# A change to a kernel

A Trainium2 kernel in raw Bass. Each change is traced through the code before it is run; then its result is given, and at the end why.

## The kernel

This version passes the check below. Parts that the changes do not touch are left out, as marked.

~~~python
from contextlib import ExitStack
import numpy as np
import concourse.bass as bass
from concourse import mybir
ALU = mybir.AluOpType
ACT = mybir.ActivationFunctionType
F32 = mybir.dt.float32
F16 = mybir.dt.float16
I32 = mybir.dt.int32
AX_X = mybir.AxisListType.X
P = 128
B = 8
S = 512
D = 512
NT = S // P
NK = D // P
KEYS = 120
EPS = 1e-5
WS = 64.0
LOWEST = -3.4028234663852886e38
H = 16
HD0 = D // H
HG = 4
NG = H // HG
STEPS = NT * NG
SLOTS = STEPS + 10
TOP = max(1, int(KEYS * 0.1))
EXP0 = float(1.0 / np.sqrt(np.float32(HD0))) / (WS * WS)
F = 2048
NM = F // P
PRO = 6
STATIONS = PRO + SLOTS
HD = 64
R = 64
KVC = 128
QC = 192
QR = QC - P
LOOKBACK = 2
# ... lines 39 to 44 stand in the diff
        self.sem = ctx.enter_context(nc.semaphore(name))
        self.per = per
    def at(self, b, n):
        return b * self.per + (n + 1)
class Chain:
    def __init__(self, sem):
        self.sem, self.n = sem, 0
    def add(self, ins):
        self.n += 1
        ins.then_inc(self.sem, 1)
        return self.n
def prime(eng, signals):
    for s in signals:
        eng.sem_inc(s.sem, 1)
# ... lines 59 to 65 stand in the diff
        sem = lambda name: ctx.enter_context(nc.semaphore(name))
        sig = lambda name, per: Signal(nc, ctx, name, per)
        wq = [sb(f"wq{h}", [P, NK, D], F16) for h in "hl"]
        wk = [sb(f"wk{h}", [P, NK, D], F16) for h in "hl"]
        wv = [sb(f"wv{h}", [P, NK, D], F16) for h in "hl"]
        wo = [sb(f"wo{h}", [P, NK, D], F16) for h in "hl"]
        ident = sb("ident", [P, P])
        gates = sb("gates", [P, 4])
        gt = sb("gt", [P, 4])
        gs = sb("gs", [P, 4])
        bq = sb("bq", [P, NG])
        bk = sb("bk", [P, NG])
        bv = sb("bv", [P, D])
        gbo = sb("gbo", [P, D])
        half = sb("half", [P, 1])
        xin = sb("xin", [P, NT, D])
        xr = sb("xr", [P, NT, D])
        xb = sb("xb", [P, NT, D])
        xn = [sb(f"xn{i}", [P, D]) for i in range(2)]
# ... lines 85 to 88 left out
        xta = [sb(f"xta{h}", [P, NK, S], F16) for h in "hl"]
        xtb = [sb(f"xtb{h}", [P, NK, S], F16) for h in "hl"]
        cx = sb("cx", [P, D])
        cxt = [sb(f"cxt{h}", [P, NK, KEYS], F16) for h in "hl"]
# ... lines 93 to 123 stand in the diff
        s_wlo = sem("s_wlo")
        s_id0 = sem("s_id0")
        s_setup = sem("s_setup")
        s_tanh = sem("s_tanh")
        s_bias = sem("s_bias")
        ld_x, ld_c, ld_b = sem("ld_x"), sem("ld_c"), sem("ld_b")
        ld_w1 = [sem("ld_w10"), sem("ld_w11")]
        ld_w2 = [sem("ld_w20"), sem("ld_w21")]
        cxt_ps, k_ps, v_ps = sig("cxt_ps", 1), sig("k_ps", 1), sig("v_ps", 1)
        xt_ps, q_ps, s_ps, pt_ps = sig("xt_ps", 2 * NT), sig("q_ps", NG), sig("s_ps", STEPS), sig("pt_ps", STEPS)
        o_ps, ao_ps, y_ps = sig("o_ps", STEPS), sig("ao_ps", NT), sig("y_ps", NT)
# ... lines 135 to 149 stand in the diff
        mid_v = io["mid"].rearrange("b (t p) d -> b p t d", p=P)
        STAGED = [(io["L0_xattn_Wk"], wk), (io["L0_xattn_Wv"], wv), (io["L0_xattn_Wq"], wq), (io["L0_xattn_Wo"], wo)]
        four = lambda ap: ap.rearrange("p (k n) -> p k n", k=4)
        def turns(eng, turn):
# ... lines 154 to 158 left out
        def _(sp):
            for n, (src, _) in enumerate(STAGED):
                if n >= 2:
                    sp.wait_ge(s_wlo, n - 1)
                sp.dma_start(four(wstage[n % 2]), src.rearrange("(k p) n -> p k n", p=P)).then_inc(s_w[n % 2], 16)
            def turn(b, c):
                if b is not None:
                    wait(sp, res1, b, 0)
# ... lines 167 to 175 stand in the diff
                            wait(sp, w1_lo, c, max(m - 1, 0))
                            sp.dma_start(w1r[m % 2][:], io["w1"][c, m]).then_inc(ld_w1[m % 2], 16)
                        if m >= 2:
                            wait(sp, w2_lo, c, max(m - 3, 0))
                            sp.dma_start(w2r[m % 2][:], io["w2"][c, m - 2]).then_inc(ld_w2[m % 2], 16)
# ... lines 181 to 187 stand in the diff
            pool.dma_start(bq[:], io["L0_xattn_bq"]).then_inc(s_const, 16)
            pool.dma_start(bk[:], io["L0_xattn_bk"]).then_inc(s_const, 16)
            nc.gpsimd.memset(ident[:], 0.0).then_inc(s_id0, 1)
            nc.gpsimd.memset(kb[0][:], 0.0).then_inc(s_id0, 1)
# ... lines 192 to 196 left out
            pool.wait_ge(s_bias, 4)
            def turn(b, c):
                def power(n):
                    wait(pool, var_done, b, n + 1)
                    nc.gpsimd.tensor_tensor(rstd[:, n:n + 1], vare[:, n:n + 1], half[:], ALU.pow).then_inc(rstd_done.sem, 1)
                if b is not None:
                    for t in range(NT):
                        power(t)
                    wait(pool, xn_done, b, NT)
                    nc.gpsimd.tensor_tensor(xin[:], xin[:], gbo[:].unsqueeze(1).to_broadcast([P, NT, D]), ALU.add)\
                        .then_inc(xa_done.sem, 1)
                if c is not None:
                    pool.wait_ge(ld_b, c * 32 + 32)
                    nc.gpsimd.tensor_tensor(gb2[:], gb2[:], gt[:, 2:3].to_broadcast([P, D]), ALU.mult).then_inc(gb2_done.sem, 1)
                    wait(pool, gb2_done, c, 1)
                    wait(pool, res1, c, NT)
# ... lines 213 to 234 stand in the diff
            for n, (_, w) in enumerate(STAGED):
                act.wait_ge(s_w[n % 2], 16 * (n // 2 + 1))
                nc.scalar.activation(w[0][:].rearrange("p k n -> p (k n)"), wstage[n % 2], ACT.Copy, scale=WS).then_inc(s_whi, 1)
            def turn(b, c):
                def x_high(n):
# ... lines 240 to 242 left out
                    if n == NT and c is not None:
                        wait(act, h_ps, c, NM)
                    nc.scalar.activation(xt[0][:, :, t * P:(t + 1) * P], four(bT[u % 2][:]), ACT.Copy).then_inc(x_hi.sem, 1)
                def q_high(g):
                    wait(act, q_ps, b, g + 1)
                    nc.scalar.activation(qt[0][:, g, :], bQ[g % 2][:], ACT.Identity, bias=bq[:, g:g + 1]).then_inc(q_hi.sem, 1)
                def w1_high(m):
                    act.wait_ge(ld_w1[m % 2], c * (16 * NM // 2) + 16 * (m // 2 + 1))
                    if m >= 2:
                        wait(act, h_ps, c, m - 1)
                    nc.scalar.activation(w1x[m % 2][0][:], w1r[m % 2][:], ACT.Copy, scale=WS).then_inc(w1_hi.sem, 1)
                def attention(k):
                    s = k - PRO
                    if k == 0:
                        wait(act, cxt_ps, b, 1)
                        nc.scalar.activation(cxt[0][:], four(bT[0][:, 0:NK * KEYS]), ACT.Copy).then_inc(cx_hi.sem, 1)
                    if k == 1:
                        wait(act, k_full, b, 1)
                        for j in range(HG):
                            r = slice(j * HD0, (j + 1) * HD0)
                            ins = nc.scalar.activation(kb[0][r, :, j, :], kf[r, :, :], ACT.Copy)
                        ins.then_inc(k_hi.sem, 1)
                    if k in (2, 3):
                        x_high(2 * k - 4)
                        x_high(2 * k - 3)
                    if k in (4, 5):
                        q_high(2 * k - 8)
# ... lines 270 to 278 stand in the diff
                        nc.scalar.activation(e[:], e[:], ACT.Exp, scale=EXP0).then_inc(e_done.sem, 1)
                    if 2 <= s < STEPS + 2:
                        i = s - 2
                        wait(act, pt_ps, b, i + 1)
                        if i >= 2:
                            wait(act, o_ps, b, i - 1)
                        nc.scalar.activation(pt[i % 2][0:KEYS], four(bP[0:KEYS, :]), ACT.Copy).then_inc(pt_copy.sem, 1)
                    if s % 4 == 0 and 0 <= (s - 8) // 4 < NT:
                        t = (s - 8) // 4
                        wait(act, ao_ps, b, t + 1)
                        if t:
                            wait(act, y_ps, b, t)
                        nc.scalar.activation(aot[0][:], four(bT[0][:]), ACT.Copy).then_inc(ao_hi.sem, 1)
# ... lines 292 to 312 stand in the diff
                    if c is not None:
                        mlp(k)
                if c is not None:
                    wait(act, res2, c, NT)
                    act.dma_start(mid_v[c], xb[:]).then_inc(x_out.sem, 16)
# ... lines 318 to 320 left out
        def _(pe):
            prime(pe, [cxt_ps, k_ps, v_ps, xt_ps, q_ps, s_ps, pt_ps, o_ps, ao_ps, y_ps, h_ps, z_ps])
            mm = nc.tensor.matmul
            def product(out, lhs, rhs, k, n):
                mm(out, lhs(0), rhs(0), start=(k == 0), stop=False)
                mm(out, lhs(0), rhs(1), start=False, stop=False)
                return mm(out, lhs(1), rhs(0), start=False, stop=(k == n - 1))
            pe.wait_ge(s_setup, 1)
            pe.wait_ge(s_bias, 4)
            pe.wait_ge(s_wlo, len(STAGED))
            def turn(b, c):
                def x_transpose(n):
# ... lines 333 to 336 left out
                    elif n >= 2:
# ... lines 338 to 341 left out
                def queries(g):
# ... lines 343 to 345 left out
                    elif g == 1:
# ... lines 347 to 349 left out
                    for k in range(NK):
                        ins = product(bQ[g % 2][:], lambda h: wq[h][:, k, g * P:(g + 1) * P], lambda h: xta[h][:, k, :], k, NK)
                    ins.then_inc(q_ps.sem, 1)
                def attention(k_):
                    s = k_ - PRO
                    if k_ == 0:
                        pe.wait_ge(ld_c, b * 16 + 16)
# ... lines 357 to 359 left out
                        ins.then_inc(cxt_ps.sem, 1)
# ... lines 361 to 376 left out
                    if 0 <= s < STEPS:
# ... lines 378 to 381 left out
                        else:
                            wait(pe, s_copy, b, s)
                        product(bS[:, 0:HG * KEYS], lambda h: qt[h][:, g, t * P:(t + 1) * P],
                                lambda h: kb[h][:, g].rearrange("p h n -> p (h n)"), 0, 1).then_inc(s_ps.sem, 1)
                    if 2 <= s < STEPS + 2:
                        i = s - 2
                        wait(pe, p_done, b, i + 1)
                        if i:
                            wait(pe, pt_copy, b, i)
                        for j in range(HG):
                            ins = nc.tensor.transpose(bP[0:KEYS, j * P:(j + 1) * P], pr[i % 2][:, j, :], ident[:])
                        ins.then_inc(pt_ps.sem, 1)
                    if 3 <= s < STEPS + 3:
                        i = s - 3
                        t, g = i // NG, i % NG
                        wait(pe, pt_copy, b, i + 1)
                        if g == 0 and t:
                            wait(pe, o_norm, b, t)
# ... lines 400 to 404 left out
                    if s % 4 == 0 and 0 <= (s - 8) // 4 < NT:
                        t = (s - 8) // 4
                        wait(pe, o_norm, b, t + 1)
                        if t == 0:
                            wait(pe, x_lo, b, NT)
                        else:
                            wait(pe, ao_lo, b, t)
                        for k in range(NK):
                            ins = nc.tensor.transpose(bT[0][:, k * P:(k + 1) * P], ao[:, k * P:(k + 1) * P], ident[:])
                        ins.then_inc(ao_ps.sem, 1)
                    if s % 4 == 1 and 0 <= (s - 9) // 4 < NT:
                        t = (s - 9) // 4
                        wait(pe, ao_lo, b, t + 1)
                        if t:
                            wait(pe, res1, b, t)
                        for k in range(NK):
                            ins = product(bY[:], lambda h: aot[h][:, k, :], lambda h: wo[h][:, k, :], k, NK)
                        ins.then_inc(y_ps.sem, 1)
                    if s % 4 == 0 and 0 <= (s - 12) // 4 < NT:
                        x_transpose(NT + (s - 12) // 4)
                def mlp(m):
                    if m < NM:
# ... lines 427 to 447 stand in the diff
                    if b is not None:
                        attention(k)
                    if c is not None:
                        mlp(k)
            turns(pe, turn)
        @block.vector
        def _(dve):
# ... lines 455 to 466 stand in the diff
                vec.scalar_tensor_tensor(w[1][:].rearrange("p k n -> p (k n)"), wstage[n % 2], WS,
                                         w[0][:].rearrange("p k n -> p (k n)"), ALU.mult, ALU.subtract).then_inc(s_wlo, 1)
            dve.wait_ge(s_bias, 4)
            dve.wait_ge(s_setup, 1)
            def turn(b, c):
                chain.n = 0
                def after(n):
                    wait(dve, dv, b, n)
                def hold(s_, n):
                    wait(dve, s_, b, n)
                    dve.nop(nofuse=True)
                def stats(n, src):
                    i = chain.add(vec.bn_stats(stat[:, n, :], src))
                    hold(dv, i)
                    i = chain.add(vec.bn_aggr(mean[:, n, :], stat[:, n, :]))
                    after(i)
                    vec.tensor_scalar(vare[:, n:n + 1], mean[:, n, 1:2], EPS, None, ALU.add).then_inc(var_done.sem, 1)
                def normalise(n, src):
                    wait(dve, rstd_done, b, n + 1)
                    if n >= 2:
                        wait(dve, xt_ps, b, n - 1)
                    vec.tensor_scalar(xn[n % 2][:], src, mean[:, n, 0:1], rstd[:, n:n + 1], ALU.subtract, ALU.mult)\
                        .then_inc(xn_done.sem, 1)
                def x_low(n):
                    t, u = n % NT, (1 + n if n < NT else 1)
                    xt = xta if n < NT else xtb
                    wait(dve, x_hi, b, n + 1)
                    vec.tensor_tensor(xt[1][:, :, t * P:(t + 1) * P], four(bT[u % 2][:]), xt[0][:, :, t * P:(t + 1) * P],
                                      ALU.subtract).then_inc(x_lo.sem, 1)
                def q_low(g):
                    wait(dve, q_hi, b, g + 1)
                    vec.scalar_tensor_tensor(qt[1][:, g, :], bQ[g % 2][:], bq[:, g:g + 1], qt[0][:, g, :], ALU.add,
                                             ALU.subtract).then_inc(q_lo.sem, 1)
                def attention(k):
                    s = k - PRO
                    if k == 0:
                        dve.wait_ge(ld_x, b * 16 + 16)
                        for t in range(NT):
                            stats(t, xin[:, t, :])
                        wait(dve, cx_hi, b, 1)
                        vec.tensor_tensor(cxt[1][:], four(bT[0][:, 0:NK * KEYS]), cxt[0][:], ALU.subtract).then_inc(cx_lo.sem, 1)
                        for t in range(2):
                            normalise(t, xin[:, t, :])
                    if k == 1:
                        wait(dve, k_ps, b, 1)
                        vec.tensor_tensor(kf[:], four(bS[:, 0:NG * KEYS]), bk[:].unsqueeze(2).to_broadcast([P, NG, KEYS]), ALU.add)\
                            .then_inc(k_full.sem, 1)
                        wait(dve, v_ps, b, 1)
                        vec.scalar_tensor_tensor(v[0:KEYS, :], bY[0:KEYS, :], 1 / WS, bv[0:KEYS, :], ALU.mult, ALU.add)\
                            .then_inc(v_done.sem, 1)
                        wait(dve, k_hi, b, 1)
                        for j in range(HG):
                            r = slice(j * HD0, (j + 1) * HD0)
                            ins = vec.tensor_tensor(kb[1][r, :, j, :], kf[r, :, :], kb[0][r, :, j, :], ALU.subtract)
# ... lines 521 to 525 left out
                                normalise(t + 2, xin[:, t + 2, :])
                    if k in (4, 5):
                        q_low(2 * k - 8)
                        q_low(2 * k - 7)
                    if 0 <= s < STEPS:
# ... lines 531 to 546 stand in the diff
                        t, g = i // NG, i % NG
                        wait(dve, e_done, b, i + 1)
                        wait(dve, top_done, b, i + 1)
                        if i >= 2:
# ... lines 551 to 558 stand in the diff
                        t = (s - 7) // 4
                        wait(dve, p_done, b, NG * (t + 1))
                        i = chain.add(vec.reciprocal(rinv[:, t, :], rsum[:, t, :]))
                        after(i)
# ... lines 563 to 568 stand in the diff
                    if s % 4 == 0 and 0 <= (s - 8) // 4 < NT:
                        t = (s - 8) // 4
                        wait(dve, ao_hi, b, t + 1)
                        vec.tensor_tensor(aot[1][:], four(bT[0][:]), aot[0][:], ALU.subtract).then_inc(ao_lo.sem, 1)
                    if s % 4 == 2 and 0 <= (s - 10) // 4 < NT:
                        t = (s - 10) // 4
                        wait(dve, y_ps, b, t + 1)
                        if t == 0:
                            wait(dve, xa_done, b, 1)
                            wait(dve, xb_done, b, 0)
                        vec.scalar_tensor_tensor(xr[:, t, :], bY[:], gs[:, 0:1], xin[:, t, :], ALU.mult, ALU.add)\
                            .then_inc(res1.sem, 1)
                        wait(dve, res1, b, t + 1)
# ... lines 582 to 585 left out
                    if s % 4 == 1 and 0 <= (s - 13) // 4 < NT:
                        x_low(NT + (s - 13) // 4)
                def w1_low(m):
                    wait(dve, w1_hi, c, m + 1)
# ... lines 590 to 618 stand in the diff
                    if c is not None:
                        mlp(k)
                if c is not None:
                    output(NT - 1)
                assert b is None or chain.n == DVE_LINKS, chain.n
            turns(dve, turn)
def layer1(nc, io):
    DVE_LINKS = 32
    with ExitStack() as ctx:
        sb = lambda name, shape, dt=F32: ctx.enter_context(nc.sbuf_tensor("l1_" + name, shape, dt))
        pb = lambda name, dt=F32: ctx.enter_context(nc.psum_tensor("l1_" + name, [P, 512], dt))
        sem = lambda name: ctx.enter_context(nc.semaphore("l1_" + name))
        sig = lambda name, per: Signal(nc, ctx, "l1_" + name, per)
        pair = lambda name, shape: [sb(name + h, shape, F16) for h in "hl"]
        kvw = pair("kvw", [P, NK, KVC])
        qdw = pair("qdw", [P, NK, QC])
        quw = pair("quw", [P, 2, 4, 512])
        kuw = pair("kuw", [P, H * HD])
        krw = pair("krw", [P, R])
        vuw = pair("vuw", [P, H * HD])
        ow = pair("ow", [P, 2 * NK, D])
        fcw = sb("fcw", [P, NK, F], F16)
        prw = sb("prw", [P, NM, D], F16)
        lru = sb("lru", [P, F], F16)
        lrz = sb("lrz", [P, S], F16)
# ... lines 644 to 646 left out
        gsc = sb("gsc", [P, D])
        gs = sb("gs", [P, 4])
# ... lines 649 to 653 left out
        xin = sb("xin", [P, NT, D])
        xr = sb("xr", [P, NT, D])
        xo = sb("xo", [P, NT, D])
        xn = [sb(f"xn{i}", [P, D]) for i in range(2)]
# ... lines 658 to 661 left out
        xt = pair("xt", [P, NK, S])
        cx = sb("cx", [P, D])
# ... lines 664 to 669 left out
        qct = pair("qct", [P, 2, S])
# ... lines 671 to 677 left out
        sc = [sb(f"sc{i}", [P, HG, KEYS]) for i in range(2)]
        ex = [sb(f"ex{i}", [P, HG, KEYS]) for i in range(3)]
# ... lines 680 to 683 left out
        ao = sb("ao", [P, 2 * D])
        aot = pair("aot", [P, 2 * NK, P])
        rl = [sb(f"rl{i}", [P, S]) for i in range(2)]
        hf = [sb(f"hf{i}", [P, S]) for i in range(2)]
        hx = [pair(f"hx{i}", [P, S]) for i in range(2)]
        zf = sb("zf", [RANK, S])
        bT = [pb("bT0"), pb("bT1")]
        bS, bW = pb("bS"), pb("bW")
        bP, bU, bO, bY = pb("bP"), pb("bU"), pb("bO"), pb("bY")
        bM = [bS, bW]
# ... lines 694 to 696 left out
        with ExitStack() as sctx:
            ssem = lambda name: sctx.enter_context(nc.semaphore("l1s_" + name))
# ... lines 699 to 701 left out
            small = sctx.enter_context(nc.sbuf_tensor("l1s_small", [P, 512], F32))
            gates, gt, gate = small[:, 0:4], small[:, 4:8], small[:, 8:9]
            asum, scale, inv = small[:, 16:36], small[:, 48:68], small[:, 80:100]
# ... lines 705 to 727 left out
            s_abs, s_scale, s_round, s_clip = ssem("abs"), ssem("scale"), ssem("round"), ssem("clip")
# ... lines 729 to 734 left out
            def _(sp):
                for n in range(NS + NTERN):
                    if n >= 2:
                        if n - 2 < NS:
                            sp.wait_ge(s_lo, n - 1)
                        else:
                            sp.wait_ge(s_round, n - 1 - NS)
                    if n < NS:
# ... lines 743 to 748 left out
                        sp.dma_start(dst, src).then_inc(s_ld[n % 2], 16)
                    else:
                        c = n - NS
                        if c < 4:
                            src = io["L1_ffn_w_fc"][c * 4 * P:(c + 1) * 4 * P, :].rearrange("(m p) n -> p m n", p=P)
                            sp.dma_start(stage[n % 2].rearrange("p (m n) -> p m n", m=4), src).then_inc(s_ld[n % 2], 16)
                        else:
                            c -= 4
                            sp.dma_start(stage[n % 2], io["L1_ffn_w_proj"][c * P:(c + 1) * P, :]).then_inc(s_ld[n % 2], 16)
            @block.gpsimd
            def _(pool):
                for dst, src in ((gates[:, 0:2], io["g_xattn"]), (gates[:, 2:4], io["g_ffn"]), (gate, io["L1_ffn_gate"])):
                    pool.dma_start(dst, src.partition_broadcast(P)).then_inc(s_const, 16)
# ... lines 762 to 777 left out
            def _(act):
                act.wait_ge(s_const, 128)
                nc.scalar.activation(gt, gates, ACT.Tanh).then_inc(s_tanh, 1)
                nc.scalar.activation(vw[0][:].rearrange("p k r -> p (k r)"), vraw, ACT.Copy, scale=WS).then_inc(s_tanh, 1)
                for n, (_, rows, cols, dst) in enumerate(SPLIT):
                    act.wait_ge(s_ld[n % 2], 16 * (n // 2 + 1))
                    nc.scalar.activation(dst[0], stage[n % 2][0:rows, 0:cols], ACT.Copy, scale=WS).then_inc(s_hi, 1)
                def shift_back(c):
# ... lines 786 to 788 left out
                    nc.scalar.activation(tern, rounded, ACT.Copy, bias=-ROUND).then_inc(s_tern, 1)
                    for q in range(4):
# ... lines 791 to 794 left out
                        nc.scalar.activation(dst, src, ACT.Copy).then_inc(s_tev, 1)
# ... lines 796 to 811 left out
                for q in range(4):
                    act.wait_ge(s_ups, q + 1)
                    cols = slice(q * 512, (q + 1) * 512)
                    nc.scalar.activation(lru[0:RANK, cols], bM[q % 2][0:RANK, :], ACT.Copy).then_inc(s_uhi, 1)
                    nc.scalar.activation(lru[64:64 + RANK, cols], bM[q % 2][0:RANK, :], ACT.Copy).then_inc(s_uhi, 1)
            @block.vector
            def _(dve):
# ... lines 819 to 822 left out
                vec.tensor_scalar(gs[:], gt, 1 / WS, None, ALU.mult).then_inc(s_small, 1)
                vec.scalar_tensor_tensor(vw[1][:].rearrange("p k r -> p (k r)"), vraw, WS, vw[0][:].rearrange("p k r -> p (k r)"),
                                         ALU.mult, ALU.subtract).then_inc(s_small, 1)
# ... lines 826 to 829 left out
                for c in range(NTERN):
# ... lines 831 to 835 left out
                    vec.tensor_scalar(scale[:, cols], asum[:, cols], 1 / w, 1e-5, ALU.mult, ALU.max).then_inc(s_scale, 1)
                    dve.wait_ge(s_scale, 2 * c + 1)
                    vec.reciprocal(inv[:, cols], scale[:, cols]).then_inc(s_scale, 1)
# ... lines 839 to 847 left out
                vec.tensor_copy(fsc[:], scale[:, 0:NM]).then_inc(s_small, 1)
                vec.tensor_tensor(us, u, inv[:, 0:NM].unsqueeze(2).to_broadcast([P, NM, RANK]), ALU.mult).then_inc(s_us, 1)
                dve.wait_ge(s_us, 1)
                vec.tensor_scalar(us, us, gate, None, ALU.mult).then_inc(s_us, 1)
                for j in range(4):
                    if j:
                        dve.wait_ge(s_gps, j)
                    vec.tensor_scalar(diag, ident[:], scale[:, 16 + j:17 + j], None, ALU.mult).then_inc(s_diag, 1)
# ... lines 856 to 861 left out
                vec.tensor_scalar(gsc[:], bT[0][:], gt[:, 3:4], None, ALU.mult).then_inc(s_g, 1)
# ... lines 863 to 886 left out
        ld_x, ld_c, ld_s = sem("ld_x"), sem("ld_c"), sem("ld_s")
        cxt_ps, kv_ps, kr_ps, v_ps, kn_ps, krt_ps = (sig("cxt_ps", 1), sig("kv_ps", 1), sig("kr_ps", 1), sig("v_ps", 2),
# ... lines 889 to 892 left out
        z1_ps, z2_ps, h_ps, m_ps, z_ps = sig("z1_ps", 1), sig("z2_ps", 1), sig("h_ps", NM), sig("m_ps", NM - 1), sig("z_ps", NT)
        cx_hi, kv_hi, kn_hi, kr_hi, v_copy = (sig("cx_hi", 1), sig("kv_hi", 1), sig("kn_hi", NG), sig("kr_hi", 1),
                                              sig("v_copy", 2))
        x_hi, qc_hi, nope, qt_hi = sig("x_hi", 2 * NT), sig("qc_hi", 2), sig("nope", 2 * NT), sig("qt_hi", STEPS)
        e_done, pt_copy, ao_hi, z_hi = sig("e_done", STEPS), sig("pt_copy", STEPS), sig("ao_hi", 2 * NT), sig("z_hi", 1)
# ... lines 898 to 901 left out
        rot, qt_lo, masked, top_done, sum_done = (sig("rot", 2 * NT), sig("qt_lo", STEPS), sig("masked", STEPS),
                                                  sig("top_done", STEPS), sig("sum_done", STEPS))
        o_norm, ao_lo, res1 = sig("o_norm", NT), sig("ao_lo", 2 * NT), sig("res1", NT)
        z_copy, z_lo, h_hi, h_lo, y_sc = sig("z_copy", 1), sig("z_lo", 1), sig("h_hi", NM), sig("h_lo", NM), sig("y_sc", NT)
        dv = sig("dv", DVE_LINKS)
        rstd_done, spread, shifted, roped, res2 = (sig("rstd_done", 2 * NT), sig("spread", 1), sig("shifted", STEPS),
# ... lines 908 to 913 left out
        def _(sp):
            with sp.Fori(0, B) as b:
                wait(sp, res1, b, 0)
                sp.dma_start(xin[:], x_v[b]).then_inc(ld_x, 16)
                sp.dma_start(cx[0:KEYS, :], io["ctx_1024"][b]).then_inc(ld_c, 16)
                sp.dma_start(segi[:], io["seg"][b]).then_inc(ld_s, 16)
                wait(sp, res2, b, NT)
                sp.dma_start(out_v[b], xo[:]).then_inc(x_out.sem, 16)
            sp.wait_ge(x_out.sem, B * 16 + 1)
        @block.gpsimd
        def _(pool):
            prime(pool, [rstd_done, spread, shifted, roped, res2, x_out])
            with pool.Fori(0, B) as b:
                def power(n):
                    wait(pool, var_done, b, n + 1)
                    nc.gpsimd.tensor_tensor(rstd[:, n:n + 1], vare[:, n:n + 1], half[:], ALU.pow).then_inc(rstd_done.sem, 1)
# ... lines 930 to 965 left out
        def _(act):
            prime(act, [cx_hi, kv_hi, kn_hi, kr_hi, v_copy, x_hi, qc_hi, nope, qt_hi, e_done, pt_copy, ao_hi, z_hi,
                        relu_done, sq_done])
            four = lambda ap: ap.rearrange("p (k n) -> p k n", k=4)
# ... lines 970 to 1044 left out
        def _(pe):
# ... lines 1046 to 1048 left out
            def product(out, lhs, rhs, k, n):
                mm(out, lhs(0), rhs(0), start=(k == 0), stop=False)
                mm(out, lhs(0), rhs(1), start=False, stop=False)
                return mm(out, lhs(1), rhs(0), start=False, stop=(k == n - 1))
# ... lines 1053 to 1215 left out
        def _(dve):
            vec = nc.vector
            chain = Chain(dv.sem)
            four = lambda ap: ap.rearrange("p (k n) -> p k n", k=4)
            prime(dve, [cx_lo, kv_lo, kn_lo, kr_lo, kr_rope, x_lo, var_done, xn_done, qc_lo, rot, qt_lo, masked, top_done,
                        sum_done, o_norm, ao_lo, res1, z_copy, z_lo, h_hi, h_lo, y_sc, dv])
            with dve.Fori(0, B) as b:
# ... lines 1223 to 1225 left out
                def hold(s_, n):
                    wait(dve, s_, b, n)
                    dve.nop(nofuse=True)
# ... lines 1229 to 1382 left out
    return np.stack([np.cos(ang), np.sin(ang)], axis=1).astype(np.float32)
# ... lines 1384 to 1405 left out
    arrays, io = {}, {}
    for name in _INS:
        arrays[name] = np.ascontiguousarray(a[name])
        io[name] = nc.dram_tensor(name, arrays[name].shape, mybir.dt.from_np(arrays[name].dtype), kind="ExternalInput").ap()
# ... lines 1410 to 1414 left out
~~~

## The check

Each version is built for the chip and then run in the instruction-level simulator with its race detector on. The run must end, and the outputs must be finite and agree with the reference within bounds. A version can fail by a data race, a semaphore race, a deadlock, NaN or inf, wrong values, a read of memory that it has not written, or a refusal by the build. The simulator fills memory that was never written with NaN and refuses most reads of bytes that still belong to an earlier tile. The race detector takes semaphore waits and drains, with what follows from them, as order. Queue order serves between TensorE's matmuls and transposes, except in the row-tile case below; on another engine it does not order a compute instruction's write after an earlier compute instruction's read, whatever the distance. It also counts as data races, when nothing orders them, two engines on one PSUM bank and 32-partition quadrant, reads included; two matmuls from different row tiles of one tiling mode into one bank and quadrant; and two Pool instructions in which different Q7 cores both read or both write the same 16 partitions, the cores being counted from each operand's start partition. A wait on an engine's compute instruction covers its earlier compute instructions. Most reads of SBUF or PSUM bytes last written under another tensor's name are refused, padding included.

## Change 1, to the kernel above

~~~diff
--- before.py
+++ after.py
@@ -39,6 +39,8 @@
 EXP1 = float(1.0 / np.sqrt(np.float32(HD + R))) / (WS * WS)
 RANK = 16
 ROUND = 12582912.0
+GELU_C = float(np.sqrt(2.0 / np.pi))
+GELU_A = 0.044715
 ZROWS = 96
 class Signal:
     def __init__(self, nc, ctx, name, per):
@@ -59,7 +61,7 @@
 def wait(eng, s, b, n):
     eng.wait_ge(s.sem, s.at(b, n))
 def layer0(nc, io):
-    DVE_LINKS = 52
+    DVE_LINKS = 36
     with ExitStack() as ctx:
         sb = lambda name, shape, dt=F32: ctx.enter_context(nc.sbuf_tensor(name, shape, dt))
         pb = lambda name, dt=F32: ctx.enter_context(nc.psum_tensor(name, [P, 512], dt))
@@ -93,31 +95,33 @@
         kb = [sb(f"kb{h}", [P, NG, HG, KEYS], F16) for h in "hl"]
         v = sb("v", [P, D])
         qt = [sb(f"qt{h}", [P, NG, S], F16) for h in "hl"]
-        sc = [sb(f"sc{i}", [P, HG, KEYS]) for i in range(3)]
+        sc = [sb(f"sc{i}", [P, HG, KEYS]) for i in range(2)]
         ex = [sb(f"ex{i}", [P, HG, KEYS]) for i in range(2)]
         pr = [sb(f"pr{i}", [P, HG, KEYS]) for i in range(2)]
         rep = sb("rep", [P, HG, KEYS])
         kf = rep
-        top1 = [sb(f"top1{i}", [P, HG, 8]) for i in range(3)]
-        top2 = [sb(f"top2{i}", [P, HG, 8]) for i in range(3)]
+        top1 = [sb(f"top1{i}", [P, HG, 8]) for i in range(2)]
+        top2 = [sb(f"top2{i}", [P, HG, 8]) for i in range(2)]
         rsum = sb("rsum", [P, NT, H])
         rinv = sb("rinv", [P, NT, H])
         pt = [sb(f"pt{i}", [P, HG, P]) for i in range(2)]
-        ao = sb("ao", [P, D])
+        ao = cx
         aot = [sb(f"aot{h}", [P, NK, P], F16) for h in "hl"]
         b1 = sb("b1", [P, NM])
-        gb2 = sb("gb2", [P, D])
         w1r = [sb(f"w1r{i}", [P, D]) for i in range(2)]
         w2r = [sb(f"w2r{i}", [P, D]) for i in range(2)]
         w1x = [[sb(f"w1x{i}{h}", [P, D], F16) for h in "hl"] for i in range(2)]
         w2x = [sb(f"w2x{h}", [P, NM, D], F16) for h in "hl"]
-        hf = sb("hf", [P, S])
+        hp = [sb(f"hp{i}", [P, S]) for i in range(2)]
+        hu = [sb(f"hu{i}", [P, S]) for i in range(2)]
+        gb2 = hu[1]
+        b1s = sb("b1s", [P, NM])
         hx = [sb(f"hx{h}", [P, NM, S], F16) for h in "hl"]
         wstage = [hx[i][:].bitcast(F32).rearrange("p m n -> p (m n)")[:, 0:NK * D] for i in range(2)]
         bT = [pb("bT0"), pb("bT1")]
         bS, bP, bO, bY = pb("bS"), pb("bP"), pb("bO"), pb("bY")
         bQ = [bS, bY]
-        bH, bZ = pb("bH"), pb("bZ")
+        bM = [pb("bM0"), pb("bM1")]
         s_const = sem("s_const")
         s_w = [sem("s_w0"), sem("s_w1")]
         s_whi = sem("s_whi")
@@ -135,15 +139,17 @@
         h_ps, z_ps = sig("h_ps", NM), sig("z_ps", NT)
         cx_hi, k_hi, q_hi, x_hi = sig("cx_hi", 1), sig("k_hi", 1), sig("q_hi", NG), sig("x_hi", 2 * NT)
         s_copy, e_done, pt_copy, ao_hi = sig("s_copy", STEPS), sig("e_done", STEPS), sig("pt_copy", STEPS), sig("ao_hi", NT)
-        w1_hi, w2_hi, gelu_done = sig("w1_hi", NM), sig("w2_hi", NM), sig("gelu_done", NM)
+        w1_hi, w2_hi, h_read, tanh_done = sig("w1_hi", NM), sig("w2_hi", NM), sig("h_read", NM), sig("tanh_done", NM)
         cx_lo, k_full, k_lo, v_done = sig("cx_lo", 1), sig("k_full", 1), sig("k_lo", 1), sig("v_done", 1)
         q_lo, x_lo, var_done, xn_done = sig("q_lo", NG), sig("x_lo", 2 * NT), sig("var_done", 2 * NT), sig("xn_done", 2 * NT)
-        top_done, p_done, o_norm, ao_lo = sig("top_done", STEPS), sig("p_done", STEPS), sig("o_norm", NT), sig("ao_lo", NT)
+        max_done, top_done, p_done, o_norm, ao_lo = sig("max_done", STEPS), sig("top_done", STEPS), sig("p_done", STEPS), sig("o_norm", NT), sig("ao_lo", NT)
         res1, res2 = sig("res1", NT), sig("res2", NT)
         w1_lo, w2_lo, h_hi, h_lo = sig("w1_lo", NM), sig("w2_lo", NM), sig("h_hi", NM), sig("h_lo", NM)
+        gelu_done, b1s_done = sig("gelu_done", NM), sig("b1s_done", 1)
         dv = sig("dv", DVE_LINKS)
         shifted, rstd_done, xa_done = sig("shifted", STEPS), sig("rstd_done", 2 * NT), sig("xa_done", 1)
         gb2_done, xb_done = sig("gb2_done", 1), sig("xb_done", 1)
+        cubed, arg_done = sig("cubed", NM), sig("arg_done", NM)
         x_out = sig("x_out", 16)
         block = ctx.enter_context(nc.Block())
         x_v = io["x"].rearrange("b (t p) d -> b p t d", p=P)
@@ -167,9 +173,11 @@
                     sp.dma_start(xin[:], x_v[b]).then_inc(ld_x, 16)
                     sp.dma_start(cx[0:KEYS, :], io["ctx_1024"][b]).then_inc(ld_c, 16)
                 if c is not None:
-                    wait(sp, gelu_done, c, 0)
+                    wait(sp, b1s_done, c, 0)
+                    wait(sp, h_read, c, 0)
                     sp.dma_start(b1[:], io["L0_ffn_b1"][c]).then_inc(ld_b, 16)
                     wait(sp, xb_done, c, 0)
+                    wait(sp, h_lo, c, 0)
                     sp.dma_start(gb2[:], io["L0_ffn_b2"][c].partition_broadcast(P)).then_inc(ld_b, 16)
                     for m in range(NM + 2):
                         if m < NM:
@@ -181,7 +189,7 @@
             turns(sp, turn)
         @block.gpsimd
         def _(pool):
-            prime(pool, [shifted, rstd_done, xa_done, gb2_done, xb_done])
+            prime(pool, [shifted, rstd_done, xa_done, gb2_done, xb_done, cubed, arg_done])
             for dst, src in ((gates[:, 0:2], io["g_xattn"]), (gates[:, 2:4], io["g_ffn"]), (bv[:], io["L0_xattn_bv"]),
                              (gbo[:], io["L0_xattn_bo"])):
                 pool.dma_start(dst, src.partition_broadcast(P)).then_inc(s_const, 16)
@@ -213,22 +221,33 @@
                     pool.wait_ge(x_out.sem, c * 16 + 1)
                     nc.gpsimd.tensor_tensor(xb[:], xr[:], gb2[:].unsqueeze(1).to_broadcast([P, NT, D]), ALU.add)\
                         .then_inc(xb_done.sem, 1)
-                for s in range(SLOTS):
-                    if b is None:
-                        continue
-                    if s < STEPS:
-                        wait(pool, top_done, b, s + 1)
+                def attention(k):
+                    s = k - PRO
+                    if 0 <= s < STEPS:
+                        wait(pool, max_done, b, s + 1)
                         if s >= 2:
                             wait(pool, p_done, b, s - 1)
-                        nc.gpsimd.tensor_tensor(ex[s % 2][:], sc[s % 3][:],
-                                                top1[s % 3][:, :, 0:1].to_broadcast([P, HG, KEYS]), ALU.subtract)\
+                        nc.gpsimd.tensor_tensor(ex[s % 2][:], sc[s % 2][:],
+                                                top1[s % 2][:, :, 0:1].to_broadcast([P, HG, KEYS]), ALU.subtract)\
                             .then_inc(shifted.sem, 1)
                     if s % 4 == 2 and 0 <= (s - 10) // 4 < NT:
                         power(NT + (s - 10) // 4)
+                def mlp(k):
+                    m = k - 1
+                    if 0 <= m < NM:
+                        wait(pool, h_read, c, m + 1)
+                        nc.gpsimd.tensor_tensor(hu[m % 2][:], hu[m % 2][:], hp[m % 2][:], ALU.mult).then_inc(cubed.sem, 1)
+                        wait(pool, cubed, c, m + 1)
+                        nc.gpsimd.tensor_tensor(hu[m % 2][:], hu[m % 2][:], hp[m % 2][:], ALU.add).then_inc(arg_done.sem, 1)
+                for k in range(STATIONS):
+                    if b is not None:
+                        attention(k)
+                    if c is not None:
+                        mlp(k)
             turns(pool, turn)
         @block.scalar
         def _(act):
-            prime(act, [cx_hi, k_hi, q_hi, x_hi, s_copy, e_done, pt_copy, ao_hi, w1_hi, w2_hi, gelu_done])
+            prime(act, [cx_hi, k_hi, q_hi, x_hi, s_copy, e_done, pt_copy, ao_hi, w1_hi, w2_hi, h_read, tanh_done])
             act.sem_inc(x_out.sem, 1)
             act.wait_ge(s_const, 96)
             nc.scalar.activation(gt[:], gates[:], ACT.Tanh).then_inc(s_tanh, 1)
@@ -270,9 +289,9 @@
                         q_high(2 * k - 7)
                     if 0 <= s < STEPS:
                         wait(act, s_ps, b, s + 1)
-                        if s >= 3:
-                            wait(act, p_done, b, s - 2)
-                        nc.scalar.activation(sc[s % 3][:], four(bS[:, 0:HG * KEYS]), ACT.Copy).then_inc(s_copy.sem, 1)
+                        if s >= 2:
+                            wait(act, p_done, b, s - 1)
+                        nc.scalar.activation(sc[s % 2][:], four(bS[:, 0:HG * KEYS]), ACT.Copy).then_inc(s_copy.sem, 1)
                     if 1 <= s <= STEPS:
                         wait(act, shifted, b, s)
                         e = ex[(s - 1) % 2]
@@ -292,21 +311,29 @@
                     if s % 4 == 1 and 0 <= (s - 13) // 4 < NT:
                         x_high(NT + (s - 13) // 4)
                 def mlp(k):
+                    if 2 <= k < NM + 2:
+                        m = k - 2
+                        wait(act, arg_done, c, m + 1)
+                        nc.scalar.activation(hu[m % 2][:], hu[m % 2][:], ACT.Tanh, scale=GELU_C).then_inc(tanh_done.sem, 1)
+                    if 1 <= k < NM + 1:
+                        m = k - 1
+                        wait(act, h_ps, c, m + 1)
+                        if m == 0:
+                            wait(act, b1s_done, c, 1)
+                        if m >= 2:
+                            wait(act, h_lo, c, m - 1)
+                        if m == 1:
+                            wait(act, xb_done, c, 1)
+                        nc.scalar.activation(hp[m % 2][:], bM[m % 2][:], ACT.Identity, bias=b1[:, m:m + 1], scale=1 / WS)
+                        nc.scalar.activation(hu[m % 2][:], bM[m % 2][:], ACT.Square, bias=b1s[:, m:m + 1],
+                                             scale=float(np.sqrt(GELU_A)) / WS).then_inc(h_read.sem, 1)
                     if k < NM:
-                        wait(act, h_ps, c, k + 1)
-                        if k == 0:
-                            act.wait_ge(ld_b, c * 32 + 16)
-                        if k:
-                            wait(act, h_lo, c, k)
-                        nc.scalar.activation(hf[:], bH[:], ACT.Gelu_apprx_tanh, bias=b1[:, k:k + 1], scale=1 / WS)\
-                            .then_inc(gelu_done.sem, 1)
-                        if k + 2 < NM:
-                            w1_high(k + 2)
+                        if k + 1 < NM:
+                            w1_high(k + 1)
                         act.wait_ge(ld_w2[k % 2], c * (16 * NM // 2) + 16 * (k // 2 + 1))
                         nc.scalar.activation(w2x[0][:, k, :], w2r[k % 2][:], ACT.Copy, scale=WS).then_inc(w2_hi.sem, 1)
                 if c is not None:
                     w1_high(0)
-                    w1_high(1)
                 for k in range(STATIONS):
                     if b is not None:
                         attention(k)
@@ -427,21 +454,24 @@
                         wait(pe, w1_lo, c, m + 1)
                         if m == 0:
                             wait(pe, x_lo, c, 2 * NT)
-                        else:
-                            wait(pe, gelu_done, c, m)
+                            wait(pe, res2, c, 0)
+                        if m >= 2:
+                            wait(pe, h_read, c, m - 1)
                         for k in range(NK):
-                            ins = product(bH[:], lambda h: w1x[m % 2][h][:, k * P:(k + 1) * P],
+                            ins = product(bM[m % 2][:], lambda h: w1x[m % 2][h][:, k * P:(k + 1) * P],
                                           lambda h: xtb[h][:, k, :], k, NK)
                         ins.then_inc(h_ps.sem, 1)
                     else:
                         t, part = (m - NM) // 4, (m - NM) % 4
-                        if m == NM:
-                            wait(pe, h_lo, c, NM)
-                            wait(pe, w2_lo, c, NM)
-                        if part == 0 and t:
-                            wait(pe, res2, c, t)
+                        if t == 0:
+                            wait(pe, h_lo, c, 4 * part + 4)
+                            wait(pe, w2_lo, c, 4 * part + 4)
+                        if part == 0 and t < 2:
+                            wait(pe, h_read, c, NM)
+                        elif part == 0:
+                            wait(pe, res2, c, t - 1)
                         for i in range(4 * part, 4 * part + 4):
-                            ins = product(bZ[:], lambda h: hx[h][:, i, t * P:(t + 1) * P], lambda h: w2x[h][:, i, :], i, NM)
+                            ins = product(bM[t % 2][:], lambda h: hx[h][:, i, t * P:(t + 1) * P], lambda h: w2x[h][:, i, :], i, NM)
                         if part == 3:
                             ins.then_inc(z_ps.sem, 1)
                 for k in range(STATIONS):
@@ -455,12 +485,13 @@
             vec = nc.vector
             chain = Chain(dv.sem)
             prime(dve, [cx_lo, k_full, k_lo, v_done, q_lo, x_lo, var_done, xn_done, top_done, p_done, o_norm, ao_lo,
-                        res1, res2, w1_lo, w2_lo, h_hi, h_lo, dv])
+                        res1, res2, w1_lo, w2_lo, h_hi, h_lo, gelu_done, b1s_done, max_done, dv])
             dve.wait_ge(s_const, 96)
             vec.tensor_scalar(bq[:], bq[:], WS, None, ALU.mult).then_inc(s_bias, 1)
             vec.tensor_scalar(bk[:], bk[:], WS, None, ALU.mult).then_inc(s_bias, 1)
             dve.wait_ge(s_tanh, 1)
-            vec.tensor_scalar(gs[:], gt[:], 1 / WS, None, ALU.mult).then_inc(s_bias, 1)
+            vec.tensor_scalar(gs[:, 0:2], gt[:, 0:2], 1 / WS, None, ALU.mult)
+            vec.tensor_scalar(gs[:, 2:4], gt[:, 2:4], 0.5 / WS, None, ALU.mult).then_inc(s_bias, 1)
             vec.tensor_scalar(gbo[:], gbo[:], gt[:, 0:1], None, ALU.mult).then_inc(s_bias, 1)
             for n, (_, w) in enumerate(STAGED):
                 dve.wait_ge(s_whi, n + 1)
@@ -531,16 +562,17 @@
                         if s == 0:
                             wait(dve, k_lo, b, 1)
                         hold(s_copy, s + 1)
-                        if s >= 3:
-                            hold(p_done, s - 2)
+                        if s >= 2:
+                            hold(p_done, s - 1)
                         for j in range(HG):
-                            ins = vec.max(top1[s % 3][:, j, :], sc[s % 3][:, j, :])
+                            ins = vec.max(top1[s % 2][:, j, :], sc[s % 2][:, j, :])
+                        ins.then_inc(max_done.sem, 1)
+                        hold(max_done, s + 1)
+                        for j in range(HG):
+                            ins = vec.match_replace(rep[:, j, :], top1[s % 2][:, j, :], sc[s % 2][:, j, :], LOWEST)
                         hold(dv, chain.add(ins))
                         for j in range(HG):
-                            ins = vec.match_replace(rep[:, j, :], top1[s % 3][:, j, :], sc[s % 3][:, j, :], LOWEST)
-                        hold(dv, chain.add(ins))
-                        for j in range(HG):
-                            ins = vec.max(top2[s % 3][:, j, :], rep[:, j, :])
+                            ins = vec.max(top2[s % 2][:, j, :], rep[:, j, :])
                         ins.then_inc(top_done.sem, 1)
                     if 1 <= s <= STEPS:
                         i = s - 1
@@ -551,8 +583,8 @@
                             wait(dve, pt_ps, b, i - 1)
                         for j in range(HG):
                             h = g * HG + j
-                            ins = vec.scalar_tensor_tensor(pr[i % 2][:, j, :], sc[i % 3][:, j, :],
-                                                           top2[i % 3][:, j, TOP - 9:TOP - 8], ex[i % 2][:, j, :],
+                            ins = vec.scalar_tensor_tensor(pr[i % 2][:, j, :], sc[i % 2][:, j, :],
+                                                           top2[i % 2][:, j, TOP - 9:TOP - 8], ex[i % 2][:, j, :],
                                                            ALU.is_ge, ALU.mult, accum_out=rsum[:, t, h:h + 1])
                         ins.then_inc(p_done.sem, 1)
                     if s % 4 == 3 and 0 <= (s - 7) // 4 < NT:
@@ -563,6 +595,8 @@
                         wait(dve, o_ps, b, NG * (t + 1))
                         if t:
                             wait(dve, ao_ps, b, t)
+                        else:
+                            wait(dve, cxt_ps, b, 1)
                         vec.tensor_tensor(ao[:].rearrange("p (h d) -> p h d", h=H), bO[:].rearrange("p (h d) -> p h d", h=H),
                                           rinv[:, t, :].unsqueeze(2).to_broadcast([P, H, HD0]), ALU.mult)\
                             .then_inc(o_norm.sem, 1)
@@ -590,29 +624,34 @@
                     vec.scalar_tensor_tensor(w1x[m % 2][1][:], w1r[m % 2][:], WS, w1x[m % 2][0][:], ALU.mult, ALU.subtract)\
                         .then_inc(w1_lo.sem, 1)
                 def hidden(m):
+                    x = hp[m % 2]
+                    wait(dve, tanh_done, c, m + 1)
+                    vec.scalar_tensor_tensor(x[:], hu[m % 2][:], 1.0, x[:], ALU.add, ALU.mult).then_inc(gelu_done.sem, 1)
                     wait(dve, gelu_done, c, m + 1)
-                    vec.tensor_copy(hx[0][:, m, :], hf[:]).then_inc(h_hi.sem, 1)
+                    vec.tensor_copy(hx[0][:, m, :], x[:]).then_inc(h_hi.sem, 1)
                     wait(dve, h_hi, c, m + 1)
-                    vec.tensor_tensor(hx[1][:, m, :], hf[:], hx[0][:, m, :], ALU.subtract).then_inc(h_lo.sem, 1)
+                    vec.tensor_tensor(hx[1][:, m, :], x[:], hx[0][:, m, :], ALU.subtract).then_inc(h_lo.sem, 1)
                 def output(t):
                     wait(dve, z_ps, c, t + 1)
                     wait(dve, xb_done, c, 1)
-                    vec.scalar_tensor_tensor(xb[:, t, :], bZ[:], gs[:, 2:3], xb[:, t, :], ALU.mult, ALU.add)\
+                    vec.scalar_tensor_tensor(xb[:, t, :], bM[t % 2][:], gs[:, 2:3], xb[:, t, :], ALU.mult, ALU.add)\
                         .then_inc(res2.sem, 1)
                 def mlp(k):
-                    if 1 <= k <= NM:
-                        hidden(k - 1)
+                    if 2 <= k < NM + 2:
+                        hidden(k - 2)
                     if k < NM:
-                        if k + 2 < NM:
-                            w1_low(k + 2)
+                        if k + 1 < NM:
+                            w1_low(k + 1)
                         wait(dve, w2_hi, c, k + 1)
                         vec.scalar_tensor_tensor(w2x[1][:, k, :], w2r[k % 2][:], WS, w2x[0][:, k, :], ALU.mult, ALU.subtract)\
                             .then_inc(w2_lo.sem, 1)
                     if k >= NM + 4 and k % 4 == 0:
                         output((k - NM) // 4 - 1)
                 if c is not None:
+                    dve.wait_ge(ld_b, c * 32 + 16)
+                    wait(dve, h_read, c, 0)
+                    vec.tensor_scalar(b1s[:], b1[:], float(np.sqrt(GELU_A)), None, ALU.mult).then_inc(b1s_done.sem, 1)
                     w1_low(0)
-                    w1_low(1)
                 for k in range(STATIONS):
                     if b is not None:
                         attention(k)
~~~

### Trace

1. Hunks in order.
- Constants GELU_C and GELU_A are added; DVE_LINKS goes 52 to 36.
- `sc`, `top1`, `top2` go to 2 slots. `ao = cx`. `hf` is replaced by `hp`, `hu` (2 each), `gb2 = hu[1]`, and `b1s` is new. `bH`, `bZ` become `bM[0..1]`.
- Semaphores h_read, tanh_done, max_done, b1s_done, cubed, arg_done are new. gelu_done moves to the vector engine.
- SP: new waits before the b1 and gb2 loads.
- Pool: the subtract waits max_done; the new `mlp` does a multiply and an add on `hu`.
- Act: `sc` modulo 2; Gelu becomes Identity, Square and a later Tanh; one w1 tile of lookahead instead of two.
- PE: `bM[m % 2]`, with h_read and res2 waits.
- Vector: gs is split, max_done is signalled, `hidden` gains a product, and b1s is computed at the turn's start.

2. Constants and space. Chain links: 8 stats of 2 are 16, 4 reciprocals, and 16 match_replace sets, giving 36, as the assert wants. The old count was 16 + 4 + 32 = 52. Per partition, 1920 + 256 + 3·2048 = 8320 bytes go and 4·2048 + 64 = 8256 come, a net shrink. PSUM is bT two, bS, bP, bO, bY, bM two: 8 banks.

3. Primes. max_done, gelu_done and b1s_done are in the vector list; h_read and tanh_done in Act's; cubed and arg_done in Pool's. Each matches the engine that increments it. s_bias still totals 4 (bq, bk, second gs, gbo), and the wait on the second gs instruction covers the first.

4. The `sc` ring. Act at step s writes `sc[s % 2]` after `wait(act, p_done, b, s - 1)`, so product i = s-2 is done. That product waited e_done and top_done for s-2, hence Pool's subtract and the max and replace reads too. At s=0 and 1 of a new batch the old readers sit behind res1 and later vector work that Act's s_ps inputs (new k_lo, q_lo) depend on. Closed.

5. `top1`, `top2`, `rep`. At s=2, `hold(p_done, 1)` covers product 0, which read top2[0], and through e_done the Pool read of top1[0]. Could match_replace at s=1 overwrite `rep` while max2 of s=0 still reads it? `hold(max_done, s + 1)` waits on the max of s=1, which is later on the same engine and so covers max2 of s=0. `rep` is filled under its own handle before max2 reads it, after `hold(dv, ...)`.

6. Pool's subtract after max_done. It needs sc (s_copy is behind the max) and all four top1 rows; max_done rides on the fourth max. `ex[s % 2]` is still guarded by p_done(s-1).

7. `ao = cx`. Does the o_norm write at t=0 meet the PE transposes of cx? `wait(dve, cxt_ps, b, 1)` closes that, and PE had waited ld_c. The next cx load waits `res1, b, 0`, all four res1 of the earlier batch; the last follows y_ps, ao_lo, ao_hi, ao_ps(4), so every ao read is over. The handle is one, so no name change on the bytes. Rows 120 to 127 are written by o_norm before PE reads ao.

8. `gb2 = hu[1]`. The load waits h_lo(c,0), all 16 of the earlier turn; the last gelu product, its Tanh and Pool's writes precede that. Pool scales it, adds it into xb, signals xb_done. Act's first write to hu[1] is m=1, after `wait(act, xb_done, c, 1)`. m=0 touches hu[0] only.

9. b1 and b1s. The b1 load waits b1s_done(c,0) and h_read(c,0), covering both readers. The vector engine waits `ld_b, c * 32 + 16`, then h_read(c,0) before overwriting b1s. Could the gb2 load fill that 16? The Trainium skill's DMA page says two in-flight DMAs sharing a semaphore can satisfy an early wait. Yet the two loads and the threshold are the same as the removed Act wait of `c * 32 + 16`, and the SP waits between them are all on earlier-turn events in both versions; the passing check shows this pattern accepted. A small residual risk stays.

10. hp and hu rings. Act m=2 waits h_lo(1): hidden(0) has read hp[0] and hu[0]. m=0 waits b1s_done(c,1), a vector instruction after the previous turn's hidden(15), covering hp[0] and hp[1]. Square carries h_read and so covers Identity. Pool multiplies, waits cubed, adds, and raises arg_done; Tanh waits it; the vector product waits tanh_done and writes hp in place; the copy waits gelu_done; the subtract waits h_hi. All Pool operands are SBUF starting at partition 0, so cores keep to their own partitions.

11. bM. PE m=2 waits h_read(1), when both Act reads of m=0 are done. m=0 waits res2(c,0), covering the previous turn's outputs from both banks. z at t=0 and, through the same condition, t=1 wait h_read(16); t=2 waits res2(1), t=3 res2(2), each being the previous user of its bank. The vector engine reads bM[t % 2] while PE fills the other bank.

12. Partial z waits. At t=0, part p needs rows 4p to 4p+3: h_lo(4p+4) and w2_lo(4p+4). Later t are covered by part 3's 16. w1x: w1_high(m) waits h_ps(m-1); for m = 0 and 1 Act had waited h_ps(16) in the prior turn.

13. Does a cycle exist early in a turn? Pool enters its loop only after xn_done(b,4), ld_b, res1(c,NT). Act at k=2 does its x_high work first, then Tanh waits arg_done(1). The vector engine at k=1 needs w1_hi(3) and w2_hi(2), both Act at k=1, which needs h_ps(1) and b1s_done, not Pool's loop. The normalise of tiles 2 and 3 belongs to the partly omitted lines before `k in (4, 5)`; `normalise(t + 2, ...)` is nested after x_low for the k=2 tiles, and needs Act's k=2 attention only. Pool is then released.

14. Steady state. At station k Pool needs h_read(k) from Act's k; Act needs arg_done(k-1) from Pool's k-1 and h_lo(k-2) from the vector engine's k-1; vector needs tanh_done(k-1) from Act's k. At k=16, PE waits h_read(16) after its own attention, and Act gets h_ps(16) from PE k=15. At k=20 output(0) has z_ps(1) from k=19. No cycle. SP's w1 load waits w1_lo(m-1), met at vector station m-2.

15. Values. Square gives A·x², since b1s is √A·b1 and the scale √A/64. Times x, plus x, Tanh with scale √(2/π), then (tanh+1)·x is twice gelu; gs column 2 carries 0.5/64. gb2 uses gt and is not halved; column 0 keeps 1/64.

16. Weighing. No fault was found. The riskiest access is the gb2 load into hu[1], closed by `wait(sp, h_lo, c, 0)` and, on the other side, `wait(act, xb_done, c, 1)`. The forecast is that the version passes, the omitted lines and the shared ld_b being the remaining doubt.

Verdict before the run: it passes the check (chance of passing: 86 in 100).

### Result

The version failed with a semaphore race.

~~~text
SemaphoreRace: DVE (I-8541) waits for semaphore $111 ld_b >= 16, which can be met by SP (I-93) (incremented it to 16) and also by SP (I-100) (incremented it to 32): on hardware the wait may pass after either.
~~~

## Trying a fix

The message names the vector engine's new `dve.wait_ge(ld_b, c * 32 + 16)` at c = 0. SP (I-93), the b1 load, raises `ld_b` to 16; SP (I-100), the gb2 load, raises it to 32. SP's waits between them, `xb_done` and `h_lo` at (c, 0), concern the earlier turn, so the gb2 increment is ordered neither after this wait nor after b1's landing. The sixteen counts may be a mixture, and b1 stale. Step 9 saw this but trusted the removed Act wait, which stood behind `h_ps` and the w1 loads issued later; the new wait opens the turn. A repair can count both loads or give b1 its own semaphore. Waiting for 32 changes one line, and the next b1 load already waits for `b1s_done`, hence comes after this wait.

~~~diff
--- before.py
+++ after.py
@@ -649,5 +649,5 @@
                         output((k - NM) // 4 - 1)
                 if c is not None:
-                    dve.wait_ge(ld_b, c * 32 + 16)
+                    dve.wait_ge(ld_b, c * 32 + 32)
                     wait(dve, h_read, c, 0)
                     vec.tensor_scalar(b1s[:], b1[:], float(np.sqrt(GELU_A)), None, ALU.mult).then_inc(b1s_done.sem, 1)
~~~

Every `ld_b` increment issued up to that turn is now counted, and the next follows `b1s_done`. Pool's equal threshold is guarded through `xb_done` and `h_read`. The new risk is deadlock, but the gb2 load waits only for `xb_done` and `h_lo` of the earlier turn, which the vector engine has already passed. No count or space changes. The remaining doubt is a second fault that the first hid, perhaps in lines left out. Chance of passing: 88 in 100.

The patched version stopped with an error in the simulator.

~~~text
RuntimeError: Attempt to update semaphore #169 l1_shifted but uncleared and last updated by x_out
~~~

### A second try, on top of the first

The `ld_b` race is gone; it hid a shortage of semaphores. In declaration order `ld_b` is #111 and layer 0's `x_out` is #169, its last. The change adds six names net (`h_read`, `tanh_done`, `max_done`, `b1s_done`, `cubed`, `arg_done`); before it `x_out` was #163. Pool primes `rstd_done` and `spread` without complaint and stops at `l1_shifted`. So freed numbers are likely handed out only once fresh ones are gone: layer 1 runs through #170 to #255 and its next request gets `x_out`'s number, still nonzero. The fitting version left 92 fresh numbers, this one 86. A repair can give six back. Successive signals of one engine's compute instructions can share one counter, so five merges suffice and every completion wait survives; layer 1 stays untouched.

~~~diff
--- before.py
+++ after.py
@@ -140,15 +140,15 @@
         cx_hi, k_hi, q_hi, x_hi = sig("cx_hi", 1), sig("k_hi", 1), sig("q_hi", NG), sig("x_hi", 2 * NT)
         s_copy, e_done, pt_copy, ao_hi = sig("s_copy", STEPS), sig("e_done", STEPS), sig("pt_copy", STEPS), sig("ao_hi", NT)
-        w1_hi, w2_hi, h_read, tanh_done = sig("w1_hi", NM), sig("w2_hi", NM), sig("h_read", NM), sig("tanh_done", NM)
+        w1_hi, w2_hi, h_read = sig("w1_hi", NM), sig("w2_hi", NM), sig("h_read", 2 * NM)
         cx_lo, k_full, k_lo, v_done = sig("cx_lo", 1), sig("k_full", 1), sig("k_lo", 1), sig("v_done", 1)
         q_lo, x_lo, var_done, xn_done = sig("q_lo", NG), sig("x_lo", 2 * NT), sig("var_done", 2 * NT), sig("xn_done", 2 * NT)
-        max_done, top_done, p_done, o_norm, ao_lo = sig("max_done", STEPS), sig("top_done", STEPS), sig("p_done", STEPS), sig("o_norm", NT), sig("ao_lo", NT)
+        top_done, p_done, o_norm, ao_lo = sig("top_done", 2 * STEPS), sig("p_done", STEPS), sig("o_norm", NT), sig("ao_lo", NT)
         res1, res2 = sig("res1", NT), sig("res2", NT)
-        w1_lo, w2_lo, h_hi, h_lo = sig("w1_lo", NM), sig("w2_lo", NM), sig("h_hi", NM), sig("h_lo", NM)
-        gelu_done, b1s_done = sig("gelu_done", NM), sig("b1s_done", 1)
+        w1_lo, w2_lo, h_lo = sig("w1_lo", NM), sig("w2_lo", NM), sig("h_lo", NM)
+        gelu_done = sig("gelu_done", 2 * NM + 1)
         dv = sig("dv", DVE_LINKS)
         shifted, rstd_done, xa_done = sig("shifted", STEPS), sig("rstd_done", 2 * NT), sig("xa_done", 1)
-        gb2_done, xb_done = sig("gb2_done", 1), sig("xb_done", 1)
-        cubed, arg_done = sig("cubed", NM), sig("arg_done", NM)
+        xb_done = sig("xb_done", 2)
+        arg_done = sig("arg_done", 2 * NM)
         x_out = sig("x_out", 16)
         block = ctx.enter_context(nc.Block())
@@ -174,5 +174,5 @@
                     sp.dma_start(cx[0:KEYS, :], io["ctx_1024"][b]).then_inc(ld_c, 16)
                 if c is not None:
-                    wait(sp, b1s_done, c, 0)
+                    wait(sp, gelu_done, c, 0)
                     wait(sp, h_read, c, 0)
                     sp.dma_start(b1[:], io["L0_ffn_b1"][c]).then_inc(ld_b, 16)
@@ -190,5 +190,5 @@
         @block.gpsimd
         def _(pool):
-            prime(pool, [shifted, rstd_done, xa_done, gb2_done, xb_done, cubed, arg_done])
+            prime(pool, [shifted, rstd_done, xa_done, xb_done, arg_done])
             for dst, src in ((gates[:, 0:2], io["g_xattn"]), (gates[:, 2:4], io["g_ffn"]), (bv[:], io["L0_xattn_bv"]),
                              (gbo[:], io["L0_xattn_bo"])):
@@ -216,6 +216,6 @@
                 if c is not None:
                     pool.wait_ge(ld_b, c * 32 + 32)
-                    nc.gpsimd.tensor_tensor(gb2[:], gb2[:], gt[:, 2:3].to_broadcast([P, D]), ALU.mult).then_inc(gb2_done.sem, 1)
-                    wait(pool, gb2_done, c, 1)
+                    nc.gpsimd.tensor_tensor(gb2[:], gb2[:], gt[:, 2:3].to_broadcast([P, D]), ALU.mult).then_inc(xb_done.sem, 1)
+                    wait(pool, xb_done, c, 1)
                     wait(pool, res1, c, NT)
                     pool.wait_ge(x_out.sem, c * 16 + 1)
@@ -225,5 +225,5 @@
                     s = k - PRO
                     if 0 <= s < STEPS:
-                        wait(pool, max_done, b, s + 1)
+                        wait(pool, top_done, b, 2 * s + 1)
                         if s >= 2:
                             wait(pool, p_done, b, s - 1)
@@ -236,7 +236,7 @@
                     m = k - 1
                     if 0 <= m < NM:
-                        wait(pool, h_read, c, m + 1)
-                        nc.gpsimd.tensor_tensor(hu[m % 2][:], hu[m % 2][:], hp[m % 2][:], ALU.mult).then_inc(cubed.sem, 1)
-                        wait(pool, cubed, c, m + 1)
+                        wait(pool, h_read, c, 2 * m + 1)
+                        nc.gpsimd.tensor_tensor(hu[m % 2][:], hu[m % 2][:], hp[m % 2][:], ALU.mult).then_inc(arg_done.sem, 1)
+                        wait(pool, arg_done, c, 2 * m + 1)
                         nc.gpsimd.tensor_tensor(hu[m % 2][:], hu[m % 2][:], hp[m % 2][:], ALU.add).then_inc(arg_done.sem, 1)
                 for k in range(STATIONS):
@@ -248,5 +248,5 @@
         @block.scalar
         def _(act):
-            prime(act, [cx_hi, k_hi, q_hi, x_hi, s_copy, e_done, pt_copy, ao_hi, w1_hi, w2_hi, h_read, tanh_done])
+            prime(act, [cx_hi, k_hi, q_hi, x_hi, s_copy, e_done, pt_copy, ao_hi, w1_hi, w2_hi, h_read])
             act.sem_inc(x_out.sem, 1)
             act.wait_ge(s_const, 96)
@@ -314,15 +314,15 @@
                     if 2 <= k < NM + 2:
                         m = k - 2
-                        wait(act, arg_done, c, m + 1)
-                        nc.scalar.activation(hu[m % 2][:], hu[m % 2][:], ACT.Tanh, scale=GELU_C).then_inc(tanh_done.sem, 1)
+                        wait(act, arg_done, c, 2 * m + 2)
+                        nc.scalar.activation(hu[m % 2][:], hu[m % 2][:], ACT.Tanh, scale=GELU_C).then_inc(h_read.sem, 1)
                     if 1 <= k < NM + 1:
                         m = k - 1
                         wait(act, h_ps, c, m + 1)
                         if m == 0:
-                            wait(act, b1s_done, c, 1)
+                            wait(act, gelu_done, c, 1)
                         if m >= 2:
                             wait(act, h_lo, c, m - 1)
                         if m == 1:
-                            wait(act, xb_done, c, 1)
+                            wait(act, xb_done, c, 2)
                         nc.scalar.activation(hp[m % 2][:], bM[m % 2][:], ACT.Identity, bias=b1[:, m:m + 1], scale=1 / WS)
                         nc.scalar.activation(hu[m % 2][:], bM[m % 2][:], ACT.Square, bias=b1s[:, m:m + 1],
@@ -457,5 +457,5 @@
                             wait(pe, res2, c, 0)
                         if m >= 2:
-                            wait(pe, h_read, c, m - 1)
+                            wait(pe, h_read, c, 2 * m - 3)
                         for k in range(NK):
                             ins = product(bM[m % 2][:], lambda h: w1x[m % 2][h][:, k * P:(k + 1) * P],
@@ -468,5 +468,5 @@
                             wait(pe, w2_lo, c, 4 * part + 4)
                         if part == 0 and t < 2:
-                            wait(pe, h_read, c, NM)
+                            wait(pe, h_read, c, 2 * NM - 1)
                         elif part == 0:
                             wait(pe, res2, c, t - 1)
@@ -486,5 +486,5 @@
             chain = Chain(dv.sem)
             prime(dve, [cx_lo, k_full, k_lo, v_done, q_lo, x_lo, var_done, xn_done, top_done, p_done, o_norm, ao_lo,
-                        res1, res2, w1_lo, w2_lo, h_hi, h_lo, gelu_done, b1s_done, max_done, dv])
+                        res1, res2, w1_lo, w2_lo, h_lo, gelu_done, dv])
             dve.wait_ge(s_const, 96)
             vec.tensor_scalar(bq[:], bq[:], WS, None, ALU.mult).then_inc(s_bias, 1)
@@ -567,6 +567,6 @@
                         for j in range(HG):
                             ins = vec.max(top1[s % 2][:, j, :], sc[s % 2][:, j, :])
-                        ins.then_inc(max_done.sem, 1)
-                        hold(max_done, s + 1)
+                        ins.then_inc(top_done.sem, 1)
+                        hold(top_done, 2 * s + 1)
                         for j in range(HG):
                             ins = vec.match_replace(rep[:, j, :], top1[s % 2][:, j, :], sc[s % 2][:, j, :], LOWEST)
@@ -579,5 +579,5 @@
                         t, g = i // NG, i % NG
                         wait(dve, e_done, b, i + 1)
-                        wait(dve, top_done, b, i + 1)
+                        wait(dve, top_done, b, 2 * i + 2)
                         if i >= 2:
                             wait(dve, pt_ps, b, i - 1)
@@ -626,13 +626,13 @@
                 def hidden(m):
                     x = hp[m % 2]
-                    wait(dve, tanh_done, c, m + 1)
+                    wait(dve, h_read, c, 2 * m + 2)
                     vec.scalar_tensor_tensor(x[:], hu[m % 2][:], 1.0, x[:], ALU.add, ALU.mult).then_inc(gelu_done.sem, 1)
-                    wait(dve, gelu_done, c, m + 1)
-                    vec.tensor_copy(hx[0][:, m, :], x[:]).then_inc(h_hi.sem, 1)
-                    wait(dve, h_hi, c, m + 1)
+                    wait(dve, gelu_done, c, 2 * m + 2)
+                    vec.tensor_copy(hx[0][:, m, :], x[:]).then_inc(gelu_done.sem, 1)
+                    wait(dve, gelu_done, c, 2 * m + 3)
                     vec.tensor_tensor(hx[1][:, m, :], x[:], hx[0][:, m, :], ALU.subtract).then_inc(h_lo.sem, 1)
                 def output(t):
                     wait(dve, z_ps, c, t + 1)
-                    wait(dve, xb_done, c, 1)
+                    wait(dve, xb_done, c, 2)
                     vec.scalar_tensor_tensor(xb[:, t, :], bM[t % 2][:], gs[:, 2:3], xb[:, t, :], ALU.mult, ALU.add)\
                         .then_inc(res2.sem, 1)
@@ -651,5 +651,5 @@
                     dve.wait_ge(ld_b, c * 32 + 32)
                     wait(dve, h_read, c, 0)
-                    vec.tensor_scalar(b1s[:], b1[:], float(np.sqrt(GELU_A)), None, ALU.mult).then_inc(b1s_done.sem, 1)
+                    vec.tensor_scalar(b1s[:], b1[:], float(np.sqrt(GELU_A)), None, ALU.mult).then_inc(gelu_done.sem, 1)
                     w1_low(0)
                 for k in range(STATIONS):
~~~

Layer 0 returns to its former number of semaphores, with `x_out` at #163, so layer 1 fits as before. Each merged pair alternates strictly: read m before Tanh m, maximum s before top s, multiply before add. A wait counts as far as it did, and `(c, 0)` waits cover the whole earlier turn. New risks are an off-by-one threshold or a left-out line that uses a removed name or old count; a further hidden fault is also possible. Chance of passing: 84 in 100.

The patched version passed the check.

The run confirms that both faults are gone together; no run tested the five merges one by one, and the patched version was not run on a chip. The wait for 32 cures the race. It also makes `b1s` wait for the gb2 load, which it does not read. One merged group is a triple, not a "pair": `b1s_done`, `gelu_done`, `h_hi`. Nor does every wait count only as far as it did: the b1 load's two `(c, 0)` waits now also take in the earlier turn's last Tanh and last `hx[0]` copy. How layer 1 uses up #170 to #255 was a guess, since part of its declarations is left out.

## Why change 1 failed

Two rules decide the case. The first is the message's: of two loads on one semaphore, the increment that a wait does not count must come after that wait, or after the increments that it counts, unless it is settled before the wait. The gb2 load's increment did none of these. Before the change Act's wait stood behind `wait(act, h_ps, c, k + 1)`, and that signal needs the first w1 load, issued after both bias loads.

The second is a budget. The Trainium skill's quick reference gives 256 hardware semaphores per NeuronCore; some are reserved, and both layers draw on the rest. A number that is still nonzero may be used under a new name only once it is back at zero, as after a clear. The earlier version likely fitted without any reuse between layers; six more signals in layer 0 used up that room.

A chip could be harmed by the first fault too (not run). The skill's DMA page says a shared semaphore can reach its threshold from a later DMA's early engine completions, before the earlier DMA has fully landed. `b1s` would then be computed from stale `b1`.

The trace in hindsight. Step 9 asked the right question and cited the right rule, then closed it with "the passing check shows this pattern accepted". It compared the threshold and the SP waits, but not the place of the wait.

The old order was likely why the checker saw both increments as past. On a chip, the strongly ordered semaphore writes would support it only if the w1 load uses every engine that the two bias loads use. The change put the wait ahead of `w1_low(0)`, so that order was gone. Step 9's remark that the SP waits concern earlier turns was itself the sign that nothing separates the loads. Step 16 then counted it as remaining doubt while stating "No fault was found".

Step 2 counted chain links, bytes and banks but no semaphores, and step 3 checked the new signals' primes without counting the signals. That is where the second fault went unseen. The patched version keeps layer 0 at its former number.

Step 14 also has a harmless slip: `w1_lo(m-1)` is met by `w1_low(m - 2)`, which the vector engine runs at station m-3 (for m = 2, before the loop), not m-2.

To carry over. When a change moves a wait on a semaphore shared by two DMA loads, list what the old position had already waited for. If the second load is neither settled before the new position, nor held back until after the wait or until the first load has landed, an intermediate threshold does not identify the first. When a change adds signals, count semaphores over the whole program.
